# A change to a kernel

A Trainium2 kernel in raw Bass. Each change is traced through the code before it is run; then its result is given, and at the end why.

## The inputs

From the reference program:

~~~python
kernel_name = 'mk_lm_tower_d2_tok_ids768_r4_14fdee'
~~~

The reference program's inputs, by name, type and shape:

~~~text
x: int32 [16, 128]
itok_BS_2_399970: int32 [16, 128]
L0_tok_word_emb: float32 [30522, 192]
L0_tok_pos_emb: float32 [128, 192]
L0_tok_type_emb: float32 [2, 192]
L0_tok_ln_gamma: float32 [192]
L0_tok_ln_beta: float32 [192]
L0_tok_wvec: float32 [400001, 75]
L0_tok_g2b_w: float32 [192, 75]
L0_tok_g2b_b: float32 [192]
L0_tok_gate_w: float32 [1, 192]
L0_tok_gate_b: float32 [1]
L0_attn_Wq: float32 [192, 192]
L0_attn_Wk: float32 [192, 192]
L0_attn_Wv: float32 [192, 192]
L0_attn_Wu: float32 [192, 192]
L0_attn_Wg: float32 [36, 192]
L0_attn_Wo: float32 [192, 192]
L0_attn_prior_mu: float32 [1, 1, 12, 16]
L0_attn_prior_log_tau: float32 [1, 1, 12, 1]
L0_ffn_g1: float32 [192]
L0_ffn_b1: float32 [192]
L0_ffn_g2: float32 [192]
L0_ffn_b2: float32 [192]
L0_ffn_Wr: float32 [192]
L0_ffn_br: float32 []
L0_ffn_Wq: float32 [192, 192]
L0_ffn_bq: float32 [192]
L0_ffn_Wk: float32 [192, 192]
L0_ffn_bk: float32 [192]
L0_ffn_Wv: float32 [192, 192]
L0_ffn_bv: float32 [192]
L0_ffn_Wo: float32 [192, 192]
L0_ffn_bo: float32 [192]
L0_ffn_Wm: float32 [192, 192]
L0_ffn_bm: float32 [192]
L0_ffn_W1: float32 [192, 768]
L0_ffn_bf1: float32 [768]
L0_ffn_W2: float32 [768, 192]
L0_ffn_bf2: float32 [192]
L1_attn_U_Q: float32 [96, 192]
L1_attn_V_Q: float32 [192, 96]
L1_attn_U_K: float32 [96, 192]
L1_attn_V_K: float32 [192, 96]
L1_attn_U_V: float32 [96, 192]
L1_attn_V_V: float32 [192, 96]
L1_attn_bias_q: float32 [192]
L1_attn_bias_k: float32 [192]
L1_attn_bias_v: float32 [192]
L1_attn_M_U: float32 [16, 64]
L1_attn_M_V: float32 [64, 16]
L1_ffn_gate_w: float32 [8, 192]
L1_ffn_w1: float32 [8, 192, 768]
L1_ffn_b1: float32 [8, 768]
L1_ffn_w2: float32 [8, 768, 192]
L1_ffn_b2: float32 [8, 192]
~~~

## The kernel

This version passes the check below. Parts that the changes do not touch are left out, as marked.

~~~python
import numpy as np
import concourse.bass as bass
from concourse import mybir
from contextlib import ExitStack
F32 = mybir.dt.float32
I32 = mybir.dt.int32
U32 = mybir.dt.uint32
ALU = mybir.AluOpType
ACT = mybir.ActivationFunctionType
AX = mybir.AxisListType
B, S, D = 16, 128, 192
G = 4
NG = B // G
C, CW = 2, 96
H, HD = 12, 16
HC = H // C
WV = 75
F = 768
FJ = F // 128
KSEL = max(1, int(round(0.15 * S)))
NE = 8
XR = D + 2
MT = 2 * B * S // 128 + NE - 1
RING = 6
LATE = 2
NOBODY = 1 << 20
REGION = B * S
FILL = 8
ROWS = (NE * REGION + 128 + 128 * FILL - 1) // (128 * FILL) * (128 * FILL)
_C = {}
# ... lines 31 to 35 left out
NC_COLS = _n
RSTD = ("ln2", "ln3", "ln4", "ln5", "ln1", "ln6")
def rstd_of(name):
    return 1 + RSTD.index(name) + 1
AHEAD = 1
PER = dict(
    gathered=64, gathered_v=64, rstd=6, root0=1, roots=2, idx_cur=1, emb_sum=4, ln0=15, tok_scaled=4, tok_b=4, gate_dot=4,
    gate_exp=1, gate_a=2, wvT=4, gT=1, g_ready=4, g_diff=4, h_tok=4,
    ln1=15, x1T=4, xT=2, proj=4, rope=16, vug=4, qk_sq=4, norm2=6, qs=4, ks=4, qkT=8, qk_evac=8, usum=5, sdot=12,
    smax=3, s_exp=1, cum=2, gexp=1, coef=16, A0=4, A_masked=8, pv=4, pv_e=4, o_T=4,
    hln=22, onT=4, oT=2, wo=4, h_attn=4,
    ln2=15, ln3=7, zdot=4, zexp=1, score=3, n3T=4, nT=2, dg=4, bc=4, ssum=1, wsel=4, rank=22,
    sel=4, selT=2, qT=1, q_bias=2, kT=1, kT_evac=2, v2p=4, v2=2, pselT_p=4, pselT=1, lg=4, nmax=8,
    pexp=8, pnorm=12, pT_p=4, pT=2, ctx=4, ctx_m=4, ctxT=4, asel_p=4, asel=2, attn=4, mixT=8, mix=4, hin=8, hb=8,
    ln4=15, n4T=4, n2T=2, up=6, gelu=6, down=4, h_ffn=4,
    ln5=15, x5T=4, x5T_e=2, qk1=6, qk1_e=6, v1p=4, v1=2, lg1=4, mx1=12, lg1T=8, e1=8, pv1=4, pv1_e=4, o1=4, h_l1=12,
    ln6=15, x6T=4, x6T_e=2, gate=1, smx=5, gexp2=1, topk=10, topw=10, keep=3, pos=11, counts=1, gatesT_p=4, gatesT=1, b2p=4, out_row=4, base_out=64,
)
def build(nc, a, out):
    with ExitStack() as ctx:
        def sb(name, shape, dt=F32):
            return ctx.enter_context(nc.sbuf_tensor(name, shape, dt))
        def sem(name):
            return ctx.enter_context(nc.semaphore(name))
        s = {name: sem(name) for name in PER}
        ld_ids, ld_const, ld_tok, ld_l0, ld_ffn, ld_l1, ld_w1, ld_w2 = (
            sem(n) for n in ("ld_ids", "ld_const", "ld_tok", "ld_l0", "ld_ffn", "ld_l1", "ld_w1", "ld_w2"))
        fills, setup_v, setup_p, setup_a, slots_empty = (
            sem(n) for n in ("fills", "setup_v", "setup_p", "setup_a", "slots_empty"))
        route, scattered, carried = (
            sem(n) for n in ("route", "scattered", "carried"))
        slot_in = [sem(f"slot_in{u}") for u in range(RING)]
        m_xT, m_xTe, m_up, m_gelu, m_hT, m_hTe, m_down, m_y, m_add = (
            sem(n) for n in ("m_xT", "m_xTe", "m_up", "m_gelu", "m_hT", "m_hTe", "m_down", "m_y", "m_add"))
        slots = nc.dram_tensor("slots", [ROWS, XR], F32, kind="Internal").ap()
        cst = sb("cst", [128, NC_COLS])
        def con(name, p=128):
            lo, hi = _C[name]
            return cst[0:p, lo:hi]
        ident = con("ident")
        idx_all = sb("idx_all", [128, 2, B + G], I32)
        idx_cur = sb("idx_cur", [128, 2, G], I32)
        tok_no = sb("tok_no", [128, B], I32)
        pos_type = sb("pos_type", [128, D])
        rows = sb("rows", [128, 5, D])
        gammar, betar, gatewr, wrr, bf2r = (rows[:, k, :] for k in range(5))
        cols = sb("cols", [CW, 6, C])
        g1c, b1c, g2c, b2c, bqc, bkc = (cols[:, k, :] for k in range(6))
        bf1c = sb("bf1c", [128, FJ])
        sc = sb("sc", [128, 8])
        w_g2b = sb("w_g2b", [97, D])
        w_l0 = sb("w_l0", [CW, C, 4 * D + 3 * H])
        w_l0o = sb("w_l0o", [CW, C, D])
        rtau = sb("rtau", [128, H])
        taumu = sb("taumu", [1, D])
        w_fq = sb("w_fq", [CW, C, D])
        w_fk = sb("w_fk", [CW, C, D])
        w_fv = sb("w_fv", [97, C, D])
        w_fm = sb("w_fm", [97, C, D])
        w_1q = sb("w_1q", [97, C, H, 32])
        w_1k = sb("w_1k", [97, C, H, 32])
        w_1v = sb("w_1v", [97, C, H, HD + 1])
        w_gate = sb("w_gate", [CW, C, NE])
        w_b2 = sb("w_b2", [NE, D])
        arena_e = sb("arena_e", [128, NE * C * F])
        w_e1 = arena_e[0:97, :].rearrange("p (e c n) -> p e c n", e=NE, c=C)
        arena_e7 = arena_e[:, (NE - LATE) * C * F:]
        w_up = arena_e7[0:CW, 0:C * F].rearrange("p (c n) -> p c n", c=C)
        w_down = arena_e7[:, C * F:C * F + FJ * D].rearrange("p (j n) -> p j n", j=FJ)
        w_fo = arena_e7[0:97, C * F + FJ * D:2 * C * F].rearrange("p (c n) -> p c n", c=C)
        arena_w = sb("arena_w", [128, NE * FJ * D])
        w_e2 = arena_w[:, :].rearrange("p (e j n) -> p e j n", e=NE, j=FJ)
        at = [0]
        def part(buf, at, shape, p=128):
            n = int(np.prod(shape))
            lo = at[0]
            at[0] += n
            flat = buf[0:p, lo:lo + n]
            if len(shape) == 1:
                return flat
            names = "abcd"[:len(shape)]
            return flat.rearrange(f"p ({' '.join(names)}) -> p {' '.join(names)}",
                                  **{names[k]: shape[k] for k in range(1, len(shape))})
# ... lines 119 to 128 left out
        pselT = part(arena_w, over, [G, 128], KSEL)
        assert over[0] <= at[0]
        osb = part(arena_w, [vug_at], [2, 3, 128])
        rq = part(arena_w, at, [G, 24, HD])
# ... lines 133 to 135 left out
        mx1 = part(arena_w, at, [H, 32])
        assert at[0] <= NE * FJ * D
        qk_T = sb("qk_T", [128, 2 * G * 3 * 128])
        qkT = qk_T[:, :].rearrange("p (u w m t) -> p u w m t", u=2, w=2, m=6)
        q1k1 = qk_T[:, :].rearrange("p (w j t) -> p w j t", w=2, j=3)
        big = sb("big", [128, 2 * H * 128])
        am = big[:, :].rearrange("p (u i m t) -> p u i m t", u=2, i=2, m=6)
        hid = big[:, :].rearrange("p (j t) -> p j t", j=FJ)
        eT = big[:, :].rearrange("p (u h t) -> p u h t", u=2, h=H)
        arena_b = sb("arena_b", [128, 5000])
        bt = [0]
        osum = part(arena_b, bt, [G, D])
        onrm = part(arena_b, bt, [G, D])
        qk48 = part(arena_b, bt, [2, 2, H * 64]).rearrange("p u w (h x) -> p u w h x", x=64)
        assert bt[0] <= 5000
        ct = [0]
# ... lines 152 to 158 left out
        v1 = part(arena_b, dt_, [G, H * (HD + 1)])
        att = part(arena_b, dt_, [G, D])
        h = sb("h", [128, G, D])
        x = sb("x", [128, G, D])
        xn = sb("xn", [128, G, D])
        hb = sb("hb", [128, G, D])
        xT = sb("xT", [97, C, G * 128])
        nT = sb("nT", [97, C, G * 128])
        gT = sb("gT", [97, G, 128])
# ... lines 168 to 209 left out
        posk = sb("posk", [128, 2, G, NE])
        posf = sb("posf", [128, 2, G])
        pos_i = sb("pos_i", [128, 2, G], I32)
        PS = [ctx.enter_context(nc.psum_tensor(f"ps{k}", [128, 2, 512], F32)) for k in range(4)]
        PA, PB, PC, PD = PS
        mu_mv = part(big, [0], [2, 64], 64)
        su = [0]
        u_fold = part(arena_b, su, [H, 97], HD)
        v_fold = qk_T[0:97, 0:3 * C * 97].rearrange("p (w c m) -> p w c m", w=3, c=C)
        um = part(qk_T, [3 * C * 97], [3, D], 97)
        mqk = part(qk_T, [3 * C * 97 + 3 * D], [HD], HD)
        rowtmp = part(qk_T, [3 * C * 97 + 3 * D + HD], [3, D])
        typer = rowtmp[:, 2, :]
        tau = sb("tau", [128, 3, H])
        mu_row = sb("mu_row", [1, D])
        empty = xk[:, :, :, :].rearrange("p k b c -> p (k b) c")
        rt_at = [0]
        cnt = part(arena_b, rt_at, [5, NE])
        upto = part(arena_b, rt_at, [NE, NE])
        owner = part(arena_b, rt_at, [MT, NE])
        skip = part(arena_b, rt_at, [MT, NE])
        ownf = part(arena_b, rt_at, [MT])
        rowf = part(arena_b, rt_at, [MT])
        cnt_i = sb("cnt_i", [128, 2, NE], I32)
        own_i = sb("own_i", [128, MT], I32)
        row_i = sb("row_i", [128, MT], I32)
        m_at = [0]
        xs = part(qk_T, m_at, [RING, XR])
        ym = part(qk_T, m_at, [RING, D])
        b_at = [0]
        hm_ = part(big, b_at, [2, F])
        hTm = part(big, b_at, [2, FJ, 128])
        block = ctx.enter_context(nc.Block())
        def psl(pair, b, n):
            return pair[:, b // 2, (b % 2) * n:(b % 2) * n + n]
        def part_of(pair, p, b, c, n=128):
            lo = ((b % 2) * C + c) * n
            return pair[0:p, b // 2, lo:lo + n]
        def half_of(pair, p, hf, n=128):
            return pair[0:p, hf, 0:2 * C * n].rearrange("p (b c t) -> p b c t", b=2, c=C)
        def chunks(t, hf):
            return t[0:CW, :, hf * 256:hf * 256 + 256].rearrange("p c (b t) -> p b c t", b=2)
        def half(b):
            return b // 2 * 2 + 2
        def tok(b):
            return slice(b * 128, b * 128 + 128)
        def bc(ap, axis, n):
            ap = ap.unsqueeze(axis)
            shape = list(ap.shape)
            shape[axis] = n
            return ap.to_broadcast(shape)
        KC = (97, 96)
        V_EMPTY, V_TAU = 2, 20
        V_MQK, V_UM, V_FOLDED = 21, 22, 29
        V_SETUP = 34
        R_DONE = 17
        def tiles(engine, do):
            for u in range(RING):
                do(u, u, 0)
            with engine.Fori(0, MT // RING - 1) as r:
                for u in range(RING):
                    do(r * RING + (u + RING), u, r + 1)
            for u in range(MT % RING):
                do(MT // RING * RING + u, u, MT // RING)
        def since(engine, semaphore, n):
            if not isinstance(n, int) or n > 0:
                engine.wait_ge(semaphore, n)
        def more(tile, k):
            return not isinstance(tile, int) or 0 <= tile + k < MT
        @block.sync
        def _(sp):
            def load(dst, src, sem):
                sp.dma_start(dst, src).then_inc(sem, 16)
            load(idx_all[:, :, 0:B], a["ids"], ld_ids)
            load(pos_type[:, :], a["pos"][0:S, :], ld_tok)
            load(rowtmp.rearrange("p k n -> p (k n)"), a["rows3"].partition_broadcast(128), ld_tok)
            load(rows[:, :, :].rearrange("p k n -> p (k n)"), a["rows5"].partition_broadcast(128), ld_tok)
            load(sc[:, 0:2], a["gate_br"].partition_broadcast(128), ld_tok)
            load(cst[:, :], a["consts"], ld_const)
            load(w_g2b[0:96, :], a["g2b"][0:96], ld_tok)
            load(w_g2b[96:97, :], a["g2b"][96:97], ld_tok)
            load(tau[:, 0, :], a["log_tau"].partition_broadcast(128), ld_l0)
            load(w_l0[:, :, :], a["w_l0"], ld_l0)
            load(w_l0o[:, :, :], a["w_l0o"], ld_l0)
            load(mu_row[:, :], a["mu"], ld_l0)
            load(tok_no[:, :], a["tok_no"], ld_const)
            sp.wait_ge(s["gathered"], 64)
            sp.wait_ge(s["gathered_v"], 64)
            sp.wait_ge(setup_v, V_EMPTY)
            sp.dma_start(slots.rearrange("(n p r) c -> p n (r c)", p=128, r=FILL),
                         bc(empty.rearrange("p r c -> p (r c)"), 1, ROWS // (128 * FILL))).then_inc(slots_empty, 16)
            def load_w1(lo, hi):
                for e in range(lo, hi):
                    load(w_e1[0:CW, e, :, :], a["w1"][e].rearrange("(c p) n -> p c n", c=C), ld_w1)
                load(w_e1[96:97, lo:hi, 0, :], a["eb1"][lo:hi].unsqueeze(0), ld_w1)
            load_w1(0, NE - LATE)
            def base_rows(g):
                for b in range(G):
                    sp.wait_ge(s["out_row"], AHEAD + g * PER["out_row"] + b + 1)
                    sp.dma_start(out[bass.ds(g * G + b, 1)].rearrange("a p n -> (a p) n"), xn[:, b, :])\
                        .then_inc(s["base_out"], 16)
            with sp.Fori(0, NG - 1) as g:
                base_rows(g)
            sp.wait_ge(s["keep"], AHEAD + (NG - 1) * PER["keep"] + 2)
            sp.wait_ge(s["gathered"], (NG + 1) * PER["gathered"])
            sp.wait_ge(s["gathered_v"], (NG + 1) * PER["gathered_v"])
            load_w1(NE - LATE, NE)
            for e in range(NE):
                load(w_e2[:, e, :, :], a["w2"][e].rearrange("(j p) n -> p j n", j=FJ), ld_w2)
            base_rows(NG - 1)
            sp.wait_ge(scattered, 16 * 2 * B)
            sp.wait_ge(route, R_DONE)
            def slot_load(tile, u):
                row = sp.value_load(row_i[0:1, bass.ds(tile, 1)], min_val=0, max_val=NE * REGION)
                sp.dma_start(xs[:, u, :], slots[bass.ds(row, 128), :]).then_inc(slot_in[u], 16)
            for u in range(RING):
                slot_load(u, u)
            with sp.Fori(0, MT // RING - 1) as r:
                for u in range(RING):
                    sp.wait_ge(m_add, r * (16 * RING) + 16 * (u + 1))
                    slot_load(r * RING + (u + RING), u)
            for u in range(MT % RING):
                sp.wait_ge(m_add, 16 * (MT // RING * RING - RING + u + 1))
                slot_load(MT // RING * RING + u, u)
            sp.wait_ge(m_add, 16 * MT)
        @block.gpsimd
        def _(pool):
            def gather():
                for k, (dst, table, landed) in enumerate(((emb, "word_emb", "gathered"), (wvg, "wvec", "gathered_v"))):
                    for b in range(G):
                        pool.indirect_dma_start(
                            out=dst[:, b, :], out_offset=None, in_=a[table],
                            in_offset=bass.IndirectOffsetOnAxis(ap=idx_cur[:, k, b:b + 1], axis=0),
                        ).then_inc(s[landed], 16)
# ... lines 344 to 349 left out
            def scale_token(base, tok_base):
                pool.wait_ge(s["ln0"], base + 11)
                pool.tensor_tensor(r0[:, 1, :], r0[:, 0, :], minus_half[:, :], ALU.pow).then_inc(s["root0"], 1)
                for b in range(G):
                    pool.wait_ge(s["ln0"], base + 11 + b + 1)
                    pool.tensor_tensor(btok[:, b, :], btok[:, b, :], gammar, ALU.mult).then_inc(s["tok_scaled"], 1)
                for b in range(G):
                    pool.wait_ge(s["tok_scaled"], tok_base + b + 1)
                    pool.tensor_tensor(btok[:, b, :], btok[:, b, :], betar, ALU.add).then_inc(s["tok_b"], 1)
# ... lines 359 to 362 left out
            with pool.Fori(0, NG) as g:
                def w(name, n):
                    pool.wait_ge(s[name], g * PER[name] + n)
                def ln_root(name, n=11):
                    w(name, n)
                    pool.tensor_tensor(rs[:, 1, :], rs[:, 0, :], minus_half[:, :], ALU.pow).then_inc(s["rstd"], 1)
                def carry(k):
                    return pool.tensor_tensor(spare[:, k:k + 1], minus_half[:, 0:1], minus_half[:, 0:1], ALU.add)
# ... lines 371 to 373 left out
                w("h_tok", 4)
                pool.tensor_copy(idx_cur[:, :, :], idx_all[:, :, bass.ds(g * G + G, G)]).then_inc(s["idx_cur"], 1)
                w("idx_cur", 1)
                carry(0)
# ... lines 378 to 400 left out
                pool.tensor_copy(xk[:, 1, :, 0:D], x6).then_inc(s["keep"], 1)
                pool.tensor_copy(xk[:, :, :, D + 1].bitcast(I32), bc(tok_no[:, bass.ds(g * G, G)], 1, 2)).then_inc(s["keep"], 1)
                w("keep", AHEAD + 2)
                w("topw", 7)
# ... lines 405 to 418 left out
            def add(tile, u, turn):
                pool.wait_ge(m_y, tile + 1)
                since(pool, carried, tile)
                since(pool, m_add, tile * 16)
                pool.tensor_tensor(spare[:, 0:1], minus_half[:, 0:1], minus_half[:, 0:1], ALU.add).then_inc(carried, 1)
                pool.indirect_dma_start(
                    out=rows_out, out_offset=bass.IndirectOffsetOnAxis(ap=xs[:, u, D + 1:D + 2].bitcast(I32), axis=0),
                    in_=ym[:, u, :], in_offset=None, bounds_check=B * S - 1, oob_is_err=False,
                    compute_op=ALU.add).then_inc(m_add, 16)
            tiles(pool, add)
            pool.wait_ge(m_add, 16 * MT)
        @block.scalar
        def _(act):
            A = nc.scalar.activation
            def load(dst, src, sem):
                act.dma_start(dst, src).then_inc(sem, 16)
            load(mu_mv[:, :, 0:HD], a["M_UV"], ld_l1)
            load(u_fold, a["U_fold"], ld_l1)
            for p in (slice(0, 96), slice(96, 97)):
                load(um[p, 1:3, :], a["U_rows"][p], ld_l1)
                load(v_fold[p], a["V_fold"][p], ld_l1)
            act.wait_ge(s["gathered"], 64)
            act.wait_ge(setup_v, V_TAU)
            A(tau[:, 1, :], tau[:, 0, :], ACT.Exp).then_inc(setup_a, 1)
            def word_vectors(base):
                act.wait_ge(s["wvT"], base + 4)
                A(gT[0:WV, :, :], PA[0:WV, 0, :].rearrange("p (b t) -> p b t", b=G), ACT.Copy).then_inc(s["gT"], 1)
            def token_gate(base):
                act.wait_ge(s["gate_dot"], base + 4)
                A(ga[:, 0, :], zz[:, 0, :], ACT.Exp, bias=sc[:, 0:1], scale=-1.0).then_inc(s["gate_exp"], 1)
            for dst, n in ((w_fq, "fWq"), (w_fk, "fWk"), (w_fv, "fWv"), (w_fo, "fWo"), (w_fm, "fWm")):
# ... lines 450 to 458 left out
            load(w_b2[:, :], a["b2"], ld_ffn)
            act.wait_ge(setup_v, V_SETUP)
            token_gate(0)
            with act.Fori(0, NG) as g:
                def w(name, n):
                    act.wait_ge(s[name], g * PER[name] + n)
                def done(name):
                    return s[name], 1
                for hf in range(2):
                    w("x1T", 2 * hf + 2)
                    A(chunks(xT, hf), half_of(PD, CW, hf), ACT.Copy).then_inc(*done("xT"))
                for b in range(G):
                    w("proj", b + 1)
                    A(vug[:, b, :], PS[b % 2][:, 1, 0:420], ACT.Copy).then_inc(*done("vug"))
                for b in range(G):
                    w("rope", 4 * b + 4)
# ... lines 475 to 482 left out
                def qk_evac(b):
                    for k in range(2):
                        w("qkT", 2 * b + k + 1)
                        if b >= 2:
                            w("A0", b - 1)
                        A(qkT[:, b % 2, k, :, :].rearrange("p (c j) t -> p c (j t)", c=2),
                          PS[2 * (b % 2) + k][:, :, 0:384], ACT.Copy).then_inc(*done("qk_evac"))
                def ob_evac(b):
                    w("pv", b + 1)
                    if b >= 2:
                        w("o_T", b - 1)
                    A(ob[:, b % 2, :, :].rearrange("p j t -> p (j t)"), PS[2 * (b % 2)][:, 0, 0:384], ACT.Copy)\
                        .then_inc(*done("pv_e"))
# ... lines 496 to 507 left out
                for hf in range(2):
                    w("n3T", 2 * hf + 2)
                    for c in range(C):
                        i = A(chunks(nT, hf)[:, :, c, :], half_of(PC, CW, hf)[:, :, c, :], ACT.Identity,
                              bias=b1c[:, c:c + 1], scale=g1c[:, c:c + 1])
                    i.then_inc(*done("nT"))
                for c in range(C):
                    w("kT", 1)
                    A(k2T[:, c, :], PC[0:CW, c, :], ACT.Identity, bias=bkc[:, c:c + 1]).then_inc(*done("kT_evac"))
                for hf in range(2):
                    w("v2p", 2 * hf + 2)
# ... lines 519 to 529 left out
                for b in range(G):
                    w("nmax", 2 * half(b))
                    for c in range(C):
                        A(pr[:, b, c, :], part_of(PC, HC * KSEL, b, c), ACT.Exp, bias=nx[:, 1, b, c:c + 1], scale=0.25,
                          accum_out=nx[:, 2, b, c:c + 1]).then_inc(*done("pexp"))
                for hf in range(2):
# ... lines 536 to 538 left out
                for hf in range(2):
                    w("asel_p", 2 * hf + 2)
                    A(aselb[:, 2 * hf:2 * hf + 2, :].rearrange("p b n -> p (b n)"), PC[0:KSEL, hf, 0:2 * D], ACT.Copy).then_inc(*done("asel"))
                word_vectors(g * G + G)
                for hf in range(2):
# ... lines 544 to 547 left out
                    i.then_inc(*done("n2T"))
                for j in range(FJ):
                    w("up", j + 1)
                    A(hid[:, j, :], PS[1 + j // 2][:, j % 2, :], ACT.Gelu, bias=bf1c[:, j:j + 1]).then_inc(*done("gelu"))
                for hf in range(2):
                    w("x5T", 2 * hf + 2)
                    A(chunks(xT, hf), half_of(PB, CW, hf), ACT.Copy).then_inc(*done("x5T_e"))
                token_gate(g * G + G)
                for n in range(6):
                    w("qk1", n + 1)
                    A(q1k1[:, n % 2, n // 2, :], (PC, PD, PA)[n // 2][:, n % 2, :], ACT.Copy).then_inc(*done("qk1_e"))
                for hf in range(2):
                    w("v1p", 2 * hf + 2)
                    A(v1[:, 2 * hf:2 * hf + 2, :].rearrange("p b n -> p (b n)"), PC[:, hf, 0:2 * H * (HD + 1)], ACT.Copy).then_inc(*done("v1"))
                def exps(b):
                    w("lg1T", 2 * b + 2)
                    if b >= 2:
                        w("pv1", b - 1)
                    for hf in range(2):
                        A(eT[:, b % 2, 6 * hf:6 * hf + 6, :].rearrange("p (i j) t -> p i (j t)", i=2),
                          PS[2 * (b % 2) + hf][:, :, 0:384], ACT.Exp, scale=0.25).then_inc(*done("e1"))
                def o_evac(b):
                    w("pv1", b + 1)
                    if b >= 2:
                        w("o1", b - 1)
                    A(osb[:, b % 2, :, :].rearrange("p j t -> p (j t)"), PS[2 * (b % 2)][:, 0, 0:384], ACT.Copy)\
                        .then_inc(*done("pv1_e"))
                for b in range(G):
                    exps(b)
                    o_evac(b)
                for hf in range(2):
                    w("x6T", 2 * hf + 2)
                    A(chunks(xT, hf), half_of(PA, CW, hf), ACT.Copy).then_inc(*done("x6T_e"))
                w("smx", 2)
                A(gl[:, 1, :, :], gl[:, 0, :, :], ACT.Exp).then_inc(*done("gexp2"))
                w("gatesT_p", 4)
                A(gatT[:, :, :].rearrange("p b t -> p (b t)"), PB[0:NE, 1, :], ACT.Copy).then_inc(*done("gatesT"))
            def gelu(tile, u, turn):
                act.wait_ge(m_up, tile + 1)
                since(act, m_hT, tile - 1)
                A(hm_[:, u % 2, :].rearrange("p (c n) -> p c n", c=2), PS[u % 2][:, :, 0:384], ACT.Gelu).then_inc(m_gelu, 1)
            tiles(act, gelu)
        @block.vector
        def _(dve):
            T, TS, STT = nc.vector.tensor_tensor, nc.vector.tensor_scalar, nc.vector.scalar_tensor_tensor
            steps = [0]
            def step(ins):
                ins.then_inc(setup_v, 1)
                steps[0] += 1
                return steps[0]
            fill = nc.vector.memset
            def norm(name, src, dst, ready, eps, base, root, r_):
                def own(n):
                    dve.wait_ge(s[name], base + n)
                def inc(ins):
                    ins.then_inc(s[name], 1)
                for b in range(G):
                    dve.wait_ge(*ready(b))
                    nc.vector.bn_stats(st[:, b, :], src[:, b, :]).then_inc(s[name], 1)
                own(4)
                inc(T(mv[:, 0, :], st[:, :, 1], st[:, :, 4], ALU.add))
                inc(T(mv[:, 1, :], st[:, :, 1], st[:, :, 4], ALU.subtract))
                inc(T(mv[:, 2, :], st[:, :, 2], st[:, :, 5], ALU.add))
                own(5)
                inc(TS(mv[:, 3, :], mv[:, 0, :], 0.5, None, ALU.mult))
                own(6)
                inc(T(mv[:, 4, :], mv[:, 1, :], mv[:, 1, :], ALU.mult))
                own(9)
                inc(STT(mv[:, 5, :], mv[:, 4, :], D / 4.0, mv[:, 2, :], ALU.mult, ALU.add))
                own(10)
                inc(TS(r_[:, 0, :], mv[:, 5, :], 1.0 / D, eps, ALU.mult, ALU.add))
# ... lines 619 to 622 left out
            def token_rows(turn):
                dve.wait_ge(s["gathered"], turn * PER["gathered"] + PER["gathered"])
                for b in range(G):
                    T(emb[:, b, :], emb[:, b, :], pos_type[:, :], ALU.add).then_inc(s["emb_sum"], 1)
                norm("ln0", emb, btok, lambda b: (s["emb_sum"], turn * G + b + 1), 1e-12, turn * PER["ln0"],
                     (s["root0"], turn + 1), r0)
            def token_dot(turn):
                for b in range(G):
                    dve.wait_ge(s["tok_b"], turn * G + b + 1)
                    nc.vector.tensor_tensor_reduce(
                        out=emb[:, b, :], in0=btok[:, b, :], in1=gatewr, scale=1.0, scalar=0.0, op0=ALU.mult,
                        op1=ALU.add, accum_out=zz[:, 0, b:b + 1]).then_inc(s["gate_dot"], 1)
                for b in range(G):
                    dve.wait_ge(s["g_ready"], turn * G + half(b))
                    dve.wait_ge(s["gate_dot"], turn * G + b + 1)
                    T(emb[:, b, :], psl(PD, b, D), btok[:, b, :], ALU.subtract).then_inc(s["g_diff"], 1)
            def token_mix(turn):
                dve.wait_ge(s["gate_exp"], turn + 1)
                TS(ga[:, 1, :], ga[:, 0, :], 1.0, None, ALU.add).then_inc(s["gate_a"], 1)
                dve.wait_ge(s["gate_a"], turn * 2 + 1)
                nc.vector.reciprocal(ga[:, 2, :], ga[:, 1, :]).then_inc(s["gate_a"], 1)
                dve.wait_ge(s["gate_a"], turn * 2 + 2)
                for b in range(G):
                    dve.wait_ge(s["g_diff"], turn * G + b + 1)
                    STT(btok[:, b, :], emb[:, b, :], ga[:, 2, b:b + 1], btok[:, b, :], ALU.mult, ALU.add)\
                        .then_inc(s["h_tok"], 1)
# ... lines 649 to 651 left out
            dve.wait_ge(setup_v, n)
            assert step(fill(empty[:, :, D + 1:D + 2].bitcast(I32), NOBODY)) == V_EMPTY
            step(fill(gT[64:96, :, :], 0.0))
            step(fill(gT[96:97, :, :], 1.0))
            step(fill(xT[96:97, :, :], 1.0))
            step(fill(nT[96:97, :, :], 1.0))
            step(fill(ctxT[96:97, :, :, :], 1.0))
# ... lines 659 to 701 left out
            def ln_1(turn, roots):
                norm("ln1", btok, x, lambda b: (s["h_tok"], turn * G + b + 1), 1e-5, turn * PER["ln1"],
                     (s["rstd"], roots), rs)
# ... lines 705 to 707 left out
            with dve.Fori(0, NG) as g:
                def w(name, n):
                    dve.wait_ge(s[name], g * PER[name] + n)
                def inc(ins, name):
                    ins.then_inc(s[name], 1)
                def ln(name, src, dst, ready):
                    norm(name, src, dst, lambda b: (s[ready[0]], g * PER[ready[0]] + ready[1](b)), 1e-5, g * PER[name],
                         (s["rstd"], g * PER["rstd"] + rstd_of(name)), rs)
# ... lines 716 to 779 left out
                def scale_q(b):
                    w("rope", 4 * b + 4)
                    w("coef", 16)
                    if b >= 2:
                        w("qkT", 2 * (b - 2) + 1)
                    T(qk48[:, b % 2, 0, :, 0:48].rearrange("p h (k d) -> p h k d", k=3),
                      bc(rq[:, b, 0:H, :], 2, 3), bc(cq[:, b, :, :], 3, HD), ALU.mult).then_inc(s["qs"], 1)
                def mask(b):
                    w("A0", b + 1)
                    if b >= 2:
                        w("pv", b - 1)
                    for i_ in range(2):
                        T(am[:, b % 2, i_, :, :].rearrange("p (c j) t -> p c j t", c=2),
                          PS[2 * (b % 2) + i_][:, :, 0:384].rearrange("p c (j t) -> p c j t", j=3),
                          bc(bc(con("le"), 1, 3), 1, 2), ALU.mult).then_inc(s["A_masked"], 1)
                on3 = [onrm[:, b, :].rearrange("p (h d) -> p h d", h=H) for b in range(G)]
                jk3 = [junk[:, b, :].rearrange("p (h d) -> p h d", h=H) for b in range(G)]
                def spread(b):
                    w("o_T", b + 1)
                    o = PS[2 * (b % 2) + 1][:, 0, 0:384].rearrange("p (h x) -> p h x", h=H)[:, :, 0:HD]
                    nc.vector.reduce_sum(hl[:, 0, b, :], o, AX.X).then_inc(s["hln"], 1)
                    w("hln", 4 * b + 1)
                    STT(on3[b], bc(hl[:, 0, b, :], 2, HD), -1.0 / HD, o, ALU.mult, ALU.add).then_inc(s["hln"], 1)
                    w("hln", 4 * b + 2)
                    T(jk3[b], on3[b], on3[b], ALU.mult).then_inc(s["hln"], 1)
                    w("hln", 4 * b + 3)
                    nc.vector.reduce_sum(hl[:, 1, b, :], jk3[b], AX.X).then_inc(s["hln"], 1)
# ... lines 807 to 884 left out
                for b in range(G):
                    w("lg", half(b))
                    nc.vector.reduce_max(nx[:, 0, b, :], half_of(PC, HC * KSEL, b // 2)[:, b % 2, :, :], AX.X).then_inc(s["nmax"], 1)
                    w("nmax", 2 * b + 1)
                    TS(nx[:, 1, b, :], nx[:, 0, b, :], -0.25, None, ALU.mult).then_inc(s["nmax"], 1)
# ... lines 890 to 928 left out
                def maxima(b):
                    w("lg1", b + 1)
                    for hf in range(2):
                        nc.vector.reduce_max(mx1[:, :, HD].rearrange("p (j i) -> p i j", i=4)[:, 2 * hf:2 * hf + 2, :],
                                             PS[2 * (b % 2) + hf][:, :, 0:384].rearrange("p i (j t) -> p i j t", j=3), AX.X)\
                            .then_inc(s["mx1"], 1)
                def below(b):
                    w("lg1T", 2 * b + 1)
                    T(q1k1[:, 0, :, tok(b)], q1k1[:, 0, :, tok(b)],
                      PS[2 * (b % 2)][:, 0, 0:384].rearrange("p (j t) -> p j t", j=3), ALU.add).then_inc(s["mx1"], 1)
                def attend(b):
                    w("o1", b + 1)
                    pv = PS[2 * (b % 2)][:, 0, 0:384].rearrange("p (h d) -> p h d", h=H)
                    r = r1[:, b, :]
                    at_ = att[:, b, :].rearrange("p (h d) -> p h d", h=H)
                    nc.vector.reciprocal(r, pv[:, :, HD]).then_inc(s["h_l1"], 1)
                    w("h_l1", 3 * b + 1)
                    T(at_, pv[:, :, 0:HD], bc(r, 2, HD), ALU.mult).then_inc(s["h_l1"], 1)
                    w("h_l1", 3 * b + 2)
                    T(h[:, b, :], h[:, b, :], att[:, b, :], ALU.add).then_inc(s["h_l1"], 1)
# ... lines 949 to 1013 left out
                for b in range(G):
                    w("b2p", half(b))
                    T(xn[:, b, :], h[:, b, :], psl(PC, b, D), ALU.add).then_inc(s["out_row"], 1)
            done = [0]
            def r_step(ins):
                ins.then_inc(route, 1)
                done[0] += 1
                return done[0]
            def r_wait(n):
                dve.wait_ge(route, n)
# ... lines 1024 to 1032 left out
            n = r_step(T(upto, con("le8").rearrange("p (e k) -> p e k", e=NE), bc(cnt[:, 1, :], 1, NE), ALU.mult))
            k = r_step(TS(cnt[:, 3, :], cnt[:, 1, :], -128.0, None, ALU.mult))
            r_wait(n)
            n = r_step(nc.vector.reduce_sum(cnt[:, 2, :], upto, AX.X))
            r_wait(k)
            k = r_step(TS(cnt[:, 4, :], cnt[:, 3, :], float(REGION), None, ALU.add))
            r_wait(n)
            n = r_step(T(owner, bc(con("slot"), 2, NE), bc(cnt[:, 2, :], 1, MT), ALU.is_ge))
            r_wait(k)
            r_wait(n)
            k = r_step(T(skip, owner, bc(cnt[:, 4, :], 1, MT), ALU.mult))
            n = r_step(nc.vector.reduce_sum(ownf, owner, AX.X))
            r_wait(k)
            k = r_step(nc.vector.reduce_sum(rowf, skip, AX.X))
            r_wait(n)
            n = r_step(TS(own_i[:, :], ownf, float(NE - 1), None, ALU.min))
            r_wait(k)
            k = r_step(STT(skip[:, :, 0], con("slot"), 128.0, rowf, ALU.mult, ALU.add))
            r_wait(k)
            k = r_step(TS(skip[:, :, 1], skip[:, :, 0], float(NE * REGION), None, ALU.min))
            r_wait(k)
            k = r_step(nc.vector.tensor_copy(row_i[:, :], skip[:, :, 1]))
            r_wait(k)
            r_wait(n)
            assert r_step(fill(first[:, 0:1], 0.0)) == R_DONE
            def xT_evac(tile, u):
                dve.wait_ge(m_xT, tile + 1)
                since(dve, m_up, tile - 1)
                nc.vector.tensor_copy(xT[0:CW, :, tok(u % 2)], PD[0:CW, 0, 0:256].rearrange("p (c t) -> p c t", c=C))\
                    .then_inc(m_xTe, 1)
            def hT_evac(tile, u):
                dve.wait_ge(m_hT, tile + 1)
                since(dve, m_down, tile - 1)
                nc.vector.tensor_copy(hTm[:, u % 2, :, :].rearrange("p (c j) t -> p c j t", c=2),
                                      PC[:, :, 0:384].rearrange("p c (j t) -> p c j t", j=3)).then_inc(m_hTe, 1)
            def weight(tile, u):
                dve.wait_ge(m_down, tile + 1)
                since(dve, m_add, (tile - (RING - 1)) * 16)
                TS(ym[:, u, :], PD[:, 1, 0:D], xs[:, u, D:D + 1], None, ALU.mult).then_inc(m_y, 1)
            def evacuate(tile, u, turn):
                if more(tile, 2):
                    xT_evac(tile + 2, (u + 2) % RING)
                hT_evac(tile, u)
                if more(tile, -1):
                    weight(tile - 1, (u - 1) % RING)
            xT_evac(0, 0)
            xT_evac(1, 1)
            tiles(dve, evacuate)
            weight(MT - 1, (MT - 1) % RING)
        @block.tensor
        def _(pe):
            def mm(o, l, r, start=True, stop=True):
                return nc.tensor.matmul(o, l, r, start=start, stop=stop)
            def tr(o, i, k):
                return nc.tensor.transpose(o, i, ident[0:k, 0:k])
            pe.wait_ge(ld_const, 32)
            pe.wait_ge(ld_l1, 96)
            mm(PA[0:HD, 0, 0:HD], mu_mv[:, 0, 0:HD], mu_mv[:, 1, 0:HD]).then_inc(setup_p, 1)
            pe.wait_ge(setup_v, V_MQK)
            for hh in range(H):
                i = mm(PB[0:97, 0, hh * HD:(hh + 1) * HD], u_fold[:, hh, :], mqk)
            i.then_inc(setup_p, 1)
            pe.wait_ge(setup_v, V_UM)
            for w_, (dst, lo) in enumerate(((PC, 0), (PC, D), (PB, 0))):
                for c in range(C):
                    i = mm(dst[0:KC[c], c, lo:lo + D], v_fold[:, w_, c, 0:KC[c]], um[:, w_, :])
            i.then_inc(setup_p, 1)
            pe.wait_ge(ld_tok, 96)
            def word_vectors(turn, mixed=None):
                pe.wait_ge(s["gathered_v"], turn * PER["gathered_v"] + PER["gathered_v"])
                for b in range(G):
                    tr(PA[0:WV, 0, tok(b)], wvg[:, b, :], 128).then_inc(s["wvT"], 1)
                for b in range(G):
                    pe.wait_ge(s["gT"], turn + 1)
                    if mixed is not None:
                        pe.wait_ge(s["hin"], mixed)
                    mm(psl(PD, b, D), gT[:, b, :], w_g2b[:, :]).then_inc(s["g_ready"], 1)
            word_vectors(0)
            pe.wait_ge(setup_v, V_SETUP)
            pe.wait_ge(ld_l0, 64)
            pe.wait_ge(s["g_diff"], 4)
            with pe.Fori(0, NG) as g:
                def w(name, n):
                    pe.wait_ge(s[name], g * PER[name] + n)
                def inc(ins, name):
                    ins.then_inc(s[name], 1)
                def both(o, l, r, rows=(CW, CW), extra=None):
                    mm(o, l(0)[0:rows[0]], r(0)[0:rows[0]], True, False)
                    return mm(o, l(1)[0:rows[1]], r(1)[0:rows[1]], False, True)
                for b in range(G):
                    w("ln1", 11 + b + 1)
                    for c in range(C):
                        i = tr(part_of(PD, CW, b, c), x[:, b, c * CW:(c + 1) * CW], 128)
                    inc(i, "x1T")
                for b in range(G):
                    w("xT", b // 2 + 1)
                    if b >= 2:
                        w("vug", b - 1)
                        w("rope", 4 * (b - 2) + 3)
                    for k, (lo, hi) in enumerate(((0, 384), (384, 804))):
                        i = both(PS[b % 2][:, k, 0:hi - lo], lambda c: xT[:, c, tok(b)], lambda c: w_l0[:, c, lo:hi])
                    inc(i, "proj")
                for b in range(G):
                    w("vug", b + 1)
                    mm(psl(PD, b, D), con("le"), vug[:, b, D:2 * D], True, False)
                    inc(mm(psl(PD, b, D), con("ones")[0:1, :], taumu[:, :], False, True), "usum")
                w("sdot", 12)
                inc(mm(PD[0:G * H, 0, 0:128], es[:, 1, :, :].rearrange("p b h -> p (b h)"), ident), "usum")
                w("s_exp", 1)
                inc(mm(PD[:, 0, 128:128 + G * H], eTs[:, :], ident[0:G * H, 0:G * H]), "cum")
                w("smax", 3)
                inc(mm(PD[:, 0, 192:288], con("le"), es[:, :, :, :].rearrange("p k b h -> p (k b h)")), "cum")
                def qk_turn(b):
                    w("qs", b + 1)
# ... lines 1147 to 1150 left out
                    for k in range(2):
                        if k:
                            w("ks", b + 1)
                        for m in range(6):
                            i = tr(PS[2 * (b % 2) + k][:, m // 3, (m % 3) * 128:(m % 3) * 128 + 128],
                                   qk48[:, b % 2, k, 2 * m:2 * m + 2, :].rearrange("p h x -> p (h x)"), 128)
                        inc(i, "qkT")
                def kq(b):
                    w("qk_evac", 2 * b + 2)
                    for m in range(6):
                        for i_ in range(2):
                            r = slice(64 * i_, 64 * i_ + 48)
                            i = mm(PS[2 * (b % 2) + i_][:, m // 3, (m % 3) * 128:(m % 3) * 128 + 128],
                                   qkT[r, b % 2, 1, m, :], qkT[r, b % 2, 0, m, :])
                    inc(i, "A0")
                def av(b):
                    w("A_masked", 2 * b + 2)
                    for j in range(3):
                        for i_ in range(4):
                            hh = 4 * j + i_
                            i = mm(PS[2 * (b % 2)][32 * i_:32 * i_ + HD, 0, j * 128:(j + 1) * 128],
                                   vug[:, b, hh * HD:(hh + 1) * HD], am[:, b % 2, hh % 2, hh // 2, :])
                    inc(i, "pv")
                def ob_T(b):
                    w("pv_e", b + 1)
                    for j in range(3):
                        i = tr(PS[2 * (b % 2) + 1][:, 0, j * 128:(j + 1) * 128], ob[:, b % 2, j, :], 128)
                    inc(i, "o_T")
# ... lines 1179 to 1278 left out
                def logits(b):
# ... lines 1280 to 1285 left out
                    for j in range(3):
                        for i_ in range(4):
                            r = slice(32 * i_, 32 * i_ + HD)
                            i = mm(PS[2 * (b % 2) + i_ // 2][:, i_ % 2, j * 128:(j + 1) * 128], q1k1[r, 0, j, tok(b)],
                                   q1k1[r, 1, j, tok(b)])
                    inc(i, "lg1")
                def logits_T(b):
                    w("mx1", 3 * b + 2)
                    for j in range(3):
                        i = tr(PS[2 * (b % 2)][:, 0, j * 128:(j + 1) * 128],
                               mx1[:, 4 * j:4 * j + 4, :].rearrange("p h d -> p (h d)"), 128)
                    inc(i, "lg1T")
                    w("mx1", 3 * b + 3)
                    for j in range(3):
                        for i_ in range(4):
                            r = slice(32 * i_, 32 * i_ + HD + 1)
                            i = mm(PS[2 * (b % 2) + i_ // 2][:, i_ % 2, j * 128:(j + 1) * 128], q1k1[r, 1, j, tok(b)],
                                   q1k1[r, 0, j, tok(b)])
                    inc(i, "lg1T")
                def av1(b):
                    w("e1", 2 * b + 2)
                    for j in range(3):
                        for i_ in range(4):
                            hh = 4 * j + i_
                            i = mm(PS[2 * (b % 2)][32 * i_:32 * i_ + HD + 1, 0, j * 128:(j + 1) * 128],
                                   v1[:, b, hh * (HD + 1):(hh + 1) * (HD + 1)], eT[:, b % 2, 3 * i_ + j, :])
                    inc(i, "pv1")
                def o_T(b):
                    w("pv1_e", b + 1)
                    for j in range(3):
                        i = tr(PS[2 * (b % 2)][:, 0, j * 128:(j + 1) * 128], osb[:, b % 2, j, :], 128)
                    inc(i, "o1")
                logits(0)
                for b in range(G):
                    inc(both(psl(PC, b, H * (HD + 1)), lambda c: xT[:, c, tok(b)],
                             lambda c: w_1v[:, c, :, :].rearrange("p h d -> p (h d)"), KC), "v1p")
                logits_T(0)
                for b in range(1, G):
# ... lines 1324 to 1328 left out
                o_T(G - 1)
                for b in range(G):
                    w("ln6", 11 + b + 1)
                    for c in range(C):
                        i = tr(part_of(PA, CW, b, c), xk[:, 0, b, c * CW:(c + 1) * CW], 128)
                    inc(i, "x6T")
                for b in range(G):
                    w("x6T_e", b // 2 + 1)
                    i = both(PB[:, 0, b * NE:(b + 1) * NE], lambda c: xT[:, c, tok(b)], lambda c: w_gate[:, c, :])
                inc(i, "gate")
                w("pos", 1)
                mm(PA[:, 0, 0:G * NE], con("gt"), ohs[:, :, :].rearrange("p b e -> p (b e)"))
                inc(mm(PA[:, 0, G * NE:2 * G * NE], con("ones"), ohs[:, :, :].rearrange("p b e -> p (b e)")), "counts")
                w("topw", 10)
                for b in range(G):
                    inc(tr(PB[0:NE, 1, tok(b)], gl[:, 0, b, :], 128), "gatesT_p")
                for b in range(G):
                    w("gatesT", 1)
                    inc(mm(psl(PC, b, D), gatT[:, b, :], w_b2[:, :]), "b2p")
                w("pos", 7)
            pe.wait_ge(s["out_row"], AHEAD + NG * PER["out_row"])
            pe.wait_ge(route, R_DONE)
            pe.wait_ge(ld_w1, 16 * (NE + 2))
            def x_T(tile, u, loads):
                pe.wait_ge(slot_in[u], loads * 16)
                since(pe, m_xTe, tile)
                for c in range(C):
                    i = tr(PD[0:CW, 0, c * 128:(c + 1) * 128], xs[:, u, c * CW:(c + 1) * CW], 128)
                i.then_inc(m_xT, 1)
            def up(tile, u):
                expert = pe.value_load(own_i[0:1, bass.ds(tile, 1)], min_val=0, max_val=NE - 1)
                pe.wait_ge(m_xTe, tile + 1)
                since(pe, m_gelu, tile - 1)
                for hf in range(2):
                    for c in range(C):
                        i = mm(PS[u % 2][:, hf, 0:384], xT[0:KC[c], c, tok(u % 2)],
                               w_e1[0:KC[c], bass.ds(expert, 1), c, hf * 384:(hf + 1) * 384].rearrange("p a n -> p (a n)"),
                               c == 0, c == C - 1)
                i.then_inc(m_up, 1)
            def hidden_T(tile, u):
                pe.wait_ge(m_gelu, tile + 1)
                since(pe, m_hTe, tile)
                for j in range(FJ):
                    i = tr(PC[:, j // 3, (j % 3) * 128:(j % 3) * 128 + 128], hm_[:, u % 2, j * 128:(j + 1) * 128], 128)
                i.then_inc(m_hT, 1)
            def down(tile, u):
                expert = pe.value_load(own_i[0:1, bass.ds(tile, 1)], min_val=0, max_val=NE - 1)
                pe.wait_ge(m_hTe, tile + 1)
                since(pe, m_y, tile)
                for j in range(FJ):
                    i = mm(PD[:, 1, 0:D], hTm[:, u % 2, j, :],
                           w_e2[:, bass.ds(expert, 1), j, :].rearrange("p a n -> p (a n)"), j == 0, j == FJ - 1)
                i.then_inc(m_down, 1)
            def work(tile, u, turn):
                if more(tile, 1):
                    up(tile + 1, u + 1)
                if more(tile, 2):
                    x_T(tile + 2, (u + 2) % RING, turn + (u + 2) // RING + 1)
                hidden_T(tile, u)
                if more(tile, -1):
                    if isinstance(tile, int) and tile == 1:
                        pe.wait_ge(ld_w2, 16 * NE)
                    down(tile - 1, (u - 1) % RING)
            x_T(0, 0, 1)
            x_T(1, 1, 1)
            up(0, 0)
            tiles(pe, work)
            down(MT - 1, (MT - 1) % RING)
def _constants():
    p = np.arange(128)[:, None]
    f = np.arange(128)[None, :]
    inv = (1.0 / 10000.0 ** (np.arange(0, HD, 2, dtype=np.float32) / np.float32(HD))).astype(np.float32)
    ang = np.arange(S, dtype=np.float32)[:, None] * inv[None, :]
    sin = np.repeat(np.sin(ang), 2, axis=-1)
    sin[:, 0:HD // 2] *= -1
    parts = dict(
        ident=p == f, le=p <= f, lt=f < p, gt=f > p, ones=np.ones((128, 128)), iota=np.tile(np.arange(KSEL), (128, 1)),
        iota8=np.tile(np.arange(NE), (128, 1)),
        le8=np.tile((np.arange(NE)[None, :] <= np.arange(NE)[:, None]).reshape(1, -1), (128, 1)), hm=(p // HD == np.arange(HC)[None, :]),
        cos=np.repeat(np.cos(ang), 2, axis=-1), sin=sin, rt=np.float32(1) / (p + 1).astype(np.float32), t=p + 1,
        slot=np.tile(np.arange(MT), (128, 1)))
    return np.concatenate([np.asarray(parts[n], np.float32) for n in _C], axis=1)
def _layout(i):
    n = {k: np.asarray(v) for k, v in i.items()}
    def col(name, c=C):
        return n[name].reshape(c, -1).T
    d = {"consts": _constants()}
    d["ids"] = np.stack([n["x"].T, n["itok_BS_2_399970"].T], axis=1)
    d["tok_no"] = (np.arange(B)[None, :] * S + np.arange(S)[:, None]).astype(np.int32)
# ... lines 1418 to 1425 left out
    def by_rows(m):
        return m.reshape(C, CW, -1).transpose(1, 0, 2)
    def biased(m, bias):
        r = np.zeros((97, C, m.shape[1]), np.float32)
        r[0:CW], r[96, 0] = by_rows(m), bias
        return r
# ... lines 1432 to 1435 left out
    d["cols"] = np.stack([col(f + k) for k in ("g1", "b1", "g2", "b2", "bq", "bk")], axis=1)
    d["bf1"] = col(f + "bf1", FJ)
    for k in ("Wq", "Wk"):
        d["f" + k] = by_rows(n[f + k])
    for k, bias in (("Wv", "bv"), ("Wo", "bo"), ("Wm", "bm")):
        d["f" + k] = biased(n[f + k], n[f + bias])
    d["W1"] = by_rows(n[f + "W1"])
    d["W2"] = n[f + "W2"].reshape(FJ, 128, D).transpose(1, 0, 2)
    l = "L1_attn_"
    d["M_UV"] = np.stack([n[l + "M_U"].T, n[l + "M_V"]], axis=1)
# ... lines 1446 to 1457 left out
def kernel(**inputs):
    import concourse.bacc as bacc
    from concourse.bass_utils import run_bass_kernel_spmd
    nc = bacc.Bacc("TRN2", target_bir_lowering=False, num_devices=1)
    arrays, aps = {}, {}
    for name, v in _layout(inputs).items():
        arrays[f"in_{name}"] = v
        aps[name] = nc.dram_tensor(f"in_{name}", v.shape, mybir.dt.from_np(v.dtype), kind="ExternalInput").ap()
    out = nc.dram_tensor("out_0", (B, S, D), F32, kind="ExternalOutput").ap()
    build(nc, aps, out)
    r = run_bass_kernel_spmd(nc, [arrays], core_ids=[0])
    return r.results[0]["out_0"]
~~~

## The check

Each version is built for the chip and then run in the instruction-level simulator with its race detector on. The run must end, and the outputs must be finite and agree with the reference within bounds. A version can fail by a data race, a semaphore race, a deadlock, NaN or inf, wrong values, a read of memory that it has not written, or a refusal by the build. The simulator fills memory that was never written with NaN and refuses most reads of bytes that still belong to an earlier tile.

## Change 1, to the kernel above

~~~diff
--- before.py
+++ after.py
@@ -65,8 +65,8 @@
         route, scattered, carried = (
             sem(n) for n in ("route", "scattered", "carried"))
         slot_in = [sem(f"slot_in{u}") for u in range(RING)]
-        m_xT, m_xTe, m_up, m_gelu, m_hT, m_hTe, m_down, m_y, m_add = (
-            sem(n) for n in ("m_xT", "m_xTe", "m_up", "m_gelu", "m_hT", "m_hTe", "m_down", "m_y", "m_add"))
+        m_xT, m_xTe, m_up, m_gelu, m_down, m_y, m_add = (
+            sem(n) for n in ("m_xT", "m_xTe", "m_up", "m_gelu", "m_down", "m_y", "m_add"))
         slots = nc.dram_tensor("slots", [ROWS, XR], F32, kind="Internal").ap()
         cst = sb("cst", [128, NC_COLS])
         def con(name, p=128):
@@ -237,7 +237,6 @@
         xs = part(qk_T, m_at, [RING, XR])
         ym = part(qk_T, m_at, [RING, D])
         b_at = [0]
-        hm_ = part(big, b_at, [2, F])
         hTm = part(big, b_at, [2, FJ, 128])
         block = ctx.enter_context(nc.Block())
         def psl(pair, b, n):
@@ -584,8 +583,8 @@
                 A(gatT[:, :, :].rearrange("p b t -> p (b t)"), PB[0:NE, 1, :], ACT.Copy).then_inc(*done("gatesT"))
             def gelu(tile, u, turn):
                 act.wait_ge(m_up, tile + 1)
-                since(act, m_hT, tile - 1)
-                A(hm_[:, u % 2, :].rearrange("p (c n) -> p c n", c=2), PS[u % 2][:, :, 0:384], ACT.Gelu).then_inc(m_gelu, 1)
+                since(act, m_down, tile - 1)
+                A(hTm[:, u % 2, :, :].rearrange("p (c j) t -> p c (j t)", c=2), PS[u % 2][:, :, 0:384], ACT.Gelu).then_inc(m_gelu, 1)
             tiles(act, gelu)
         @block.vector
         def _(dve):
@@ -1060,11 +1059,6 @@
                 since(dve, m_up, tile - 1)
                 nc.vector.tensor_copy(xT[0:CW, :, tok(u % 2)], PD[0:CW, 0, 0:256].rearrange("p (c t) -> p c t", c=C))\
                     .then_inc(m_xTe, 1)
-            def hT_evac(tile, u):
-                dve.wait_ge(m_hT, tile + 1)
-                since(dve, m_down, tile - 1)
-                nc.vector.tensor_copy(hTm[:, u % 2, :, :].rearrange("p (c j) t -> p c j t", c=2),
-                                      PC[:, :, 0:384].rearrange("p c (j t) -> p c j t", j=3)).then_inc(m_hTe, 1)
             def weight(tile, u):
                 dve.wait_ge(m_down, tile + 1)
                 since(dve, m_add, (tile - (RING - 1)) * 16)
@@ -1072,7 +1066,6 @@
             def evacuate(tile, u, turn):
                 if more(tile, 2):
                     xT_evac(tile + 2, (u + 2) % RING)
-                hT_evac(tile, u)
                 if more(tile, -1):
                     weight(tile - 1, (u - 1) % RING)
             xT_evac(0, 0)
@@ -1359,21 +1352,15 @@
                 expert = pe.value_load(own_i[0:1, bass.ds(tile, 1)], min_val=0, max_val=NE - 1)
                 pe.wait_ge(m_xTe, tile + 1)
                 since(pe, m_gelu, tile - 1)
-                for hf in range(2):
-                    for c in range(C):
-                        i = mm(PS[u % 2][:, hf, 0:384], xT[0:KC[c], c, tok(u % 2)],
-                               w_e1[0:KC[c], bass.ds(expert, 1), c, hf * 384:(hf + 1) * 384].rearrange("p a n -> p (a n)"),
-                               c == 0, c == C - 1)
+                for j in range(FJ):
+                    for c in range(C):
+                        i = mm(PS[u % 2][:, j // 3, (j % 3) * 128:(j % 3) * 128 + 128],
+                               w_e1[0:KC[c], bass.ds(expert, 1), c, j * 128:(j + 1) * 128].rearrange("p a n -> p (a n)"),
+                               xT[0:KC[c], c, tok(u % 2)], c == 0, c == C - 1)
                 i.then_inc(m_up, 1)
-            def hidden_T(tile, u):
-                pe.wait_ge(m_gelu, tile + 1)
-                since(pe, m_hTe, tile)
-                for j in range(FJ):
-                    i = tr(PC[:, j // 3, (j % 3) * 128:(j % 3) * 128 + 128], hm_[:, u % 2, j * 128:(j + 1) * 128], 128)
-                i.then_inc(m_hT, 1)
             def down(tile, u):
                 expert = pe.value_load(own_i[0:1, bass.ds(tile, 1)], min_val=0, max_val=NE - 1)
-                pe.wait_ge(m_hTe, tile + 1)
+                pe.wait_ge(m_gelu, tile + 1)
                 since(pe, m_y, tile)
                 for j in range(FJ):
                     i = mm(PD[:, 1, 0:D], hTm[:, u % 2, j, :],
@@ -1384,7 +1371,6 @@
                     up(tile + 1, u + 1)
                 if more(tile, 2):
                     x_T(tile + 2, (u + 2) % RING, turn + (u + 2) // RING + 1)
-                hidden_T(tile, u)
                 if more(tile, -1):
                     if isinstance(tile, int) and tile == 1:
                         pe.wait_ge(ld_w2, 16 * NE)
~~~

### Trace

1. Hunks in order.
- Semaphores `m_hT` and `m_hTe` are dropped.
- `hm_` is dropped from `big`, so `hTm` [2, 6, 128] moves from columns 1536..3071 to 0..1535.
- `gelu` now waits on `m_down` and writes `hTm[:, u % 2]`, reading `PS[u % 2]`.
- `hT_evac` and its call leave the vector queue.
- `up` swaps its operands: 12 matmuls, stationary `w_e1` slice, moving `xT`.
- `hidden_T` and its call leave the tensor queue; `down` waits on `m_gelu`.

2. Names. Do printed lines still use something deleted? `m_hT` was used by `gelu`, `hT_evac` and `hidden_T`; `m_hTe` by `hT_evac`, `hidden_T` and `down`; `hm_` by `gelu` and `hidden_T`. Each of these is rewritten or removed. `hid` is a different view and stays. The `big` offset shrinks, so space cannot overflow: 1536 of 3072 columns.

3. Algebra of `up`. A matmul gives lhsT.T @ rhs. The stationary operand is [K, 128 hidden], the moving operand xT is [K, 128 tokens], and the output has 128 hidden partitions by 128 tokens. For j=4 the weight columns are 512..639 and the output is bank 1, columns 128..255. K is 97 for c=0 and 96 for c=1, equal on both operands. Row 96 of `w_e1` at c=0 holds `eb1` (loaded by `load(w_e1[96:97, lo:hi, 0, :]...)`), and `xT[96:97]` was filled with 1.0. The bias therefore reaches every token of its hidden row. Row 96 at c=1 is not read.

4. Layout through Gelu. The output view `"p (c j) t -> p c (j t)", c=2` has shape [128, 2, 384] and merges contiguous dims. The input is [128, 2, 384]. Block j sits at c=j//3, offset (j%3)*128 on both sides, so `hTm[p, u%2, j, t]` is hidden unit j*128+p of token t. `down` pairs it with `w_e2[:, e, j, :]`, loaded as `"(j p) n -> p j n"`: row j*128+p. This matches, and the contraction is over all 768 units.

5. PSUM groups. Three groups now share one bank: j=0,1,2 in bank 0, j=3,4,5 in bank 1. Can a start flag damage a neighbour? By the Trainium skill's page on PSUM, `first_mm` clears the bits of the whole bank and quadrants but not the data. The order is j0c0, j0c1, j1c0, j1c1; group 0 is finished when group 1 clears. No two groups are open at once, and nothing accumulates onto group 0 later. Closed. Each output is 128 fp32 columns, 512 bytes, inside one 2 KiB bank.

6. Operand legality. The stationary slice has 128 columns, the moving one 128. The weight slice has a register-held offset; previously such an offset stood on the moving side only. Could the build refuse it as stationary? In fp32 the matmul loads its own weights, so no separate load instruction is written. The Trainium skill does not say anything on a register-held stationary address. `bass.ds(expert, 1)` with `"p a n -> p (a n)"` is shaped as before. There are 12 addresses per `up` instead of 4, against 6 per `down`. This stays a small residual risk. The ScalarE read of PSUM and fp32 write to SBUF are both legal.

7. Trips. MT = 2*16*128/128 + 7 = 39. `tiles` runs 0..5, then r=0..4 for 6..35, then 36, 37, 38. RING is even, so u%2 equals tile%2, also for `up(tile + 1, u + 1)` with u+1=6, giving 0.

8. Is `hTm` overwritten early? `gelu` of tile 2 writes slot 0 with `since(act, m_down, tile - 1)`, value 1: down(0) finished. Tile 20 waits for 19: down(18) finished, same slot. Tile 38 waits for 37: down(36). Tiles 0 and 1 give -1 and 0, no wait, and their slots have no earlier tile. In the other direction, `down` of tile t waits `m_gelu` at t+1, so gelu(t) is complete. Both increments sit on the consuming or producing instruction itself, and the tensor page states that matmuls finish in order, so the last matmul's increment covers all six.

9. PSUM reuse. up(t) writes `PS[t%2]` after `m_gelu` >= t-1, so gelu(t-2) has finished reading. While gelu(t) reads PA, up(t+1) writes PB. PD bank 0 serves `x_T`, gated by `m_xTe` >= t, so evac(t-1) is done. PD bank 1 serves `down`, gated by `m_y` >= t, so weight(t-1) is done. PC has no user left in this phase.

10. xT slots. xT_evac(t) waits `m_up` >= t-1, so up(t-2), now reading xT as moving operand, has ended. up(t) waits `m_xTe` >= t+1. Closed for t=2 (value 1) and t=38 (value 37).

11. Entry from the main phase. `big` columns 0..1535 were last used by `eT` and the other views. gelu(0) waits for `m_up` 1, and the tensor queue reached up(0) only after its own reads of `eT`, after `out_row` and after `route`. `eT` was written by the scalar queue itself and read by `av1`, which precedes up(0) in order. `am` was written by the vector queue and consumed by `av`, which waited on it. The relocated `hTm` therefore meets no open access.

12. Deadlock. Tensor work(t) is up(t+1), x_T(t+2), down(t-1). up(t+1) needs gelu(t-1), which needs up(t-1) and down(t-3), issued in work(t-2). It also needs evac(t+1), from evacuate(t-1), which needs x_T(t+1) of work(t-1) and up(t-1). The vector queue before that has weight(t-3), needing down(t-3), available. down(t-1) needs gelu(t-1) and weight(t-2); the latter sits in evacuate(t-1) and needs down(t-2) from work(t-1). Each dependency points to an earlier step. First trip: work(0) does up(1) and x_T(2), no down; work(1) waits for gelu(0), then runs down(0) after `ld_w2`. Last: work(38) runs down(37), then down(38) waits `m_gelu` 39, which gelu(38) supplies after down(36). No cycle.

13. Removed vector hop. Did `hT_evac` order something else? The reload of `xs[:, u]` waits `m_add`, reached through `m_y`, then `m_down`, then tensor order after x_T. `weight` waits `m_down` and `m_add` as before. `ym` is unchanged. Waits on the monotonic counters each have one incrementing engine, so no wait is met by a stranger.

14. Weighing. Values, slots, banks and progress all close. The riskiest new access is the scalar write into `hTm[:, u % 2]` while `down` two tiles back may still read it; `since(act, m_down, tile - 1)` closes it. What remains is the register-addressed stationary operand at build. The forecast is a pass.

Verdict before the run: it passes the check (chance of passing: 91 in 100).

### Result

The version was refused by the build.

~~~text
AssertionError: a register-held lhsT / LDWEIGHTS address is not supported with float32 operands
  line 1075, in build: @block.tensor
  line 1380, in _: up(0, 0)
  line 1357, in up: i = mm(PS[u % 2][:, j // 3, (j % 3) * 128:(j % 3) * 128 + 128],
  line 1078, in mm: return nc.tensor.matmul(o, l, r, start=start, stop=stop)
~~~

## Trying a fix

Step 6 named this risk: in `up`, `w_e1` is the float32 lhsT, addressed through `bass.ds(expert, 1)`. The build refuses it at line 1357, reached from `up(0, 0)`. The stationary operand needs a static address; a vector copy into the 1536 columns left in `big` supplies it, without the hidden transposes.

~~~diff
--- before.py
+++ after.py
@@ -66,6 +66,6 @@
             sem(n) for n in ("route", "scattered", "carried"))
         slot_in = [sem(f"slot_in{u}") for u in range(RING)]
-        m_xT, m_xTe, m_up, m_gelu, m_down, m_y, m_add = (
-            sem(n) for n in ("m_xT", "m_xTe", "m_up", "m_gelu", "m_down", "m_y", "m_add"))
+        m_xT, m_xTe, m_w, m_up, m_gelu, m_down, m_y, m_add = (
+            sem(n) for n in ("m_xT", "m_xTe", "m_w", "m_up", "m_gelu", "m_down", "m_y", "m_add"))
         slots = nc.dram_tensor("slots", [ROWS, XR], F32, kind="Internal").ap()
         cst = sb("cst", [128, NC_COLS])
@@ -239,4 +239,6 @@
         b_at = [0]
         hTm = part(big, b_at, [2, FJ, 128])
+        w_s = part(big, b_at, [C, F], 97)
+        assert b_at[0] <= 2 * H * 128
         block = ctx.enter_context(nc.Block())
         def psl(pair, b, n):
@@ -1060,4 +1062,11 @@
                 nc.vector.tensor_copy(xT[0:CW, :, tok(u % 2)], PD[0:CW, 0, 0:256].rearrange("p (c t) -> p c t", c=C))\
                     .then_inc(m_xTe, 1)
+            def stage(tile):
+                expert = dve.value_load(own_i[0:1, bass.ds(tile, 1)], min_val=0, max_val=NE - 1)
+                since(dve, m_up, tile)
+                for c in range(C):
+                    nc.vector.tensor_copy(w_s[0:KC[c], c, :],
+                                          w_e1[0:KC[c], bass.ds(expert, 1), c, :].rearrange("p a n -> p (a n)"))\
+                        .then_inc(m_w, 1)
             def weight(tile, u):
                 dve.wait_ge(m_down, tile + 1)
@@ -1065,4 +1074,6 @@
                 TS(ym[:, u, :], PD[:, 1, 0:D], xs[:, u, D:D + 1], None, ALU.mult).then_inc(m_y, 1)
             def evacuate(tile, u, turn):
+                if more(tile, 1):
+                    stage(tile + 1)
                 if more(tile, 2):
                     xT_evac(tile + 2, (u + 2) % RING)
@@ -1071,4 +1082,6 @@
             xT_evac(0, 0)
             xT_evac(1, 1)
+            dve.wait_ge(ld_w1, 16 * (NE + 2))
+            stage(0)
             tiles(dve, evacuate)
             weight(MT - 1, (MT - 1) % RING)
@@ -1350,5 +1363,5 @@
                 i.then_inc(m_xT, 1)
             def up(tile, u):
-                expert = pe.value_load(own_i[0:1, bass.ds(tile, 1)], min_val=0, max_val=NE - 1)
+                pe.wait_ge(m_w, tile * 2 + 2)
                 pe.wait_ge(m_xTe, tile + 1)
                 since(pe, m_gelu, tile - 1)
@@ -1356,5 +1369,5 @@
                     for c in range(C):
                         i = mm(PS[u % 2][:, j // 3, (j % 3) * 128:(j % 3) * 128 + 128],
-                               w_e1[0:KC[c], bass.ds(expert, 1), c, j * 128:(j + 1) * 128].rearrange("p a n -> p (a n)"),
+                               w_s[0:KC[c], c, j * 128:(j + 1) * 128],
                                xT[0:KC[c], c, tok(u % 2)], c == 0, c == C - 1)
                 i.then_inc(m_up, 1)
~~~

Every lhsT now has a static address. `hTm` and `w_s` fill exactly 3072 columns. `up(t)` waits for both copies; `stage(t + 1)` waits for `m_up` at t + 1, so one buffer is safe. Placing `stage(t + 1)` before `xT_evac(t + 2)` avoids a cycle. New risks are `value_load` and its registers on the vector queue, and a left-out user of the upper half of `big`. They look smaller than the closed fault. Chance of passing: 83 in 100.

The patched version passed the check.

The run confirms the staged copies, their waits and the added vector register load together; no hunk was tested alone, and the patched version was not run on a chip. The patch cures the fault and keeps the operand swap. With one buffer, `stage(t + 1)` cannot overlap `up(t)`, and the vector queue gets two copies per tile where the change had removed one. That `w_s` meets no other view of `big` rested partly on left-out lines.

## Why change 1 failed

The rule comes from the builder's assertion: with float32 operands, `lhsT` must have an address fixed at build time. A tile number known at build time does not help, because the expert is still read from `own_i`.

The original kernel was protected by operand order: `xT` with a fixed address was stationary and the register-addressed `w_e1` was moving. `down` still has that order.

On a chip. The build refuses this version, so no program exists and nothing reaches a chip.

The trace in hindsight. Step 6 went wrong. It asked whether the build could refuse the offset as stationary, then answered "In fp32 the matmul loads its own weights, so no separate load instruction is written". That fact about an omitted instruction says nothing about whether the implied weight load may take its address from a register.

The step set the matter down as "a small residual risk", and step 14 forecast a pass. The printed code showed the three deciding facts: `expert` comes from `pe.value_load`, `w_e1` is F32, and the swap moves it from the third to the second argument of `mm`. In the printed MoE tile loop, register-held slices had been moving operands only. The refusal itself still had to be known from the builder's rules.

Step 9's "While gelu(t) reads PA, up(t+1) writes PB" holds for even t only; for odd t the pair is reversed. Its conclusion stands.

To carry over. When a change swaps matmul operands, check whether the new `lhsT` has a register-held address and what its dtype is: with float32 operands this builder refuses it, though in this kernel it accepts such an address on the moving side, where all three operands start at partition 0. Copying the selected weights to a fixed address first, with waits in both directions, avoids the refusal.
